# A change to a kernel

A Trainium2 kernel in raw Bass. Each change is traced through the code before it is run; then its result is given, and at the end why.

## The inputs

The reference program's inputs, by name, type and shape:

~~~text
L0_attn_x: float32 [8, 1024, 512]
L0_attn_Wq: float32 [512, 512]
L0_attn_bq: float32 [512]
L0_attn_Wk: float32 [512, 512]
L0_attn_bk: float32 [512]
L0_attn_Wv: float32 [512, 512]
L0_attn_bv: float32 [512]
L0_attn_Wo: float32 [512, 512]
L0_attn_bo: float32 [512]
L0_ffn_fast_b: float32 [16, 16]
L0_ffn_w_fc: float32 [2048, 512]
L0_ffn_w_proj: float32 [512, 2048]
L0_ffn_u: float32 [2048, 16]
L0_ffn_v: float32 [16, 512]
L0_ffn_gate: float32 []
~~~

## The kernel

This version passes the check below. Parts that the changes do not touch are left out, as marked.

~~~python
from contextlib import ExitStack
import concourse.bass as bass
from concourse import mybir
P = 128
BATCH, SEQ, D = 8, 1024, 512
HEADS, HD = 16, 32
HIDDEN, RANK = 2048, 16
WINDOW = 256
STEP = 256
TILES = STEP // P
PER_SEQ = SEQ // STEP
NSTEP = BATCH * PER_SEQ
KD = D // P
KH = HIDDEN // P
GROUP = P // HD
NGROUP = HEADS // GROUP
SLOTS = NGROUP * TILES * GROUP
NKC = WINDOW // P + 1
WIN = NKC * P
RING = 2 * STEP
ST = 3 * HD
HALF = GROUP * TILES // 2
KAPPA = 2.0 ** 15
QK_BITS = 11
LR = 6 * RANK
EXP_LN_SET = 6
EPS = 1e-5
XS = 2.0 ** 11
NEG = -1e38
F32, F16, BF16, U32 = mybir.dt.float32, mybir.dt.float16, mybir.dt.bfloat16, mybir.dt.uint32
ALU, ACT, AX = mybir.AluOpType, mybir.ActivationFunctionType, mybir.AxisListType
RADD, RMAX = bass.bass_isa.ReduceOp.add, bass.bass_isa.ReduceOp.max
A_STATS, A_NORM, XT_SLOT = {36: 0, 46: 1}, {38: 0, 48: 1}, {51: 0, 54: 1}
QK_SLOT = {27: (0, 0), 29: (0, 1), 31: (1, 0), 33: (1, 1), 39: (2, 0), 41: (2, 1), 47: (3, 0), 49: (3, 1)}
V_SLOT = {35: (0, 0), 37: (0, 1), 43: (1, 0), 45: (1, 1)}
QK_POS, V_POS = (2, 3, 5, 7), (4, 6)
STACK_SLOT = {21: 0, 29: 1, 37: 2, 45: 3}
X_SLOT = {24: 0}
XR_SLOT = {16: 0, 17: 1}
WO_SLOT = {18: (0, 0), 19: (0, 1), 21: (1, 0), 23: (1, 1)}
Y_NORM, B_STATS, B_NORM = {23: 0, 27: 1}, {25: 0, 29: 1}, {27: 0, 31: 1}
X2_SLOT = {28: 0, 32: 1}
Z_SLOT = {36: 0}
FF1_SLOT = {40 + 2 * m: m for m in range(8)}
FF2_PIECES = 4
FF2_SLOT = {56 + 2 * n: (n // 4, n % 4) for n in range(8)}
BEGIN, FIRST, DRAIN = -2, 5, 3
LAG_EXP, LAG_PARTS, LAG_SHIFT, LAG_PLACE = 1, 2, 3, 4
LAG_T, LAG_TEXP, LAG_MASK, LAG_PV, LAG_OT_HI, LAG_OT_LO = 12, 13, 14, 16, 17, 18
def need(eng, sem, value):
    if isinstance(value, int) and value <= 0:
        return
    eng.wait_ge(sem, value)
def settled_wait(eng, consts, sem, value):
    if not isinstance(value, int):
        value = eng.to_reg(value)
    eng.wait_ge(consts, 1)
    eng.wait_ge(sem, value)
class Iteration:
    def __init__(self, t, p):
        self.t, self.p = t, p
    def has(self, k):
        return not isinstance(self.t, int) or 0 <= self.t + k < NSTEP
    def step(self, k):
        return self.t + k, (self.p + k) % PER_SEQ
# ... lines 66 to 74 left out
def due(it, table, slot, lag, base):
    for back in range(3):
        entry = table.get(slot - lag + back * SLOTS)
        if entry is not None and it.has(base - back):
            yield (*it.step(base - back), entry)
def lagged(it, slot, lag):
    j = slot - lag
    back = 0 if j >= 0 else 1
    return (it.has(-back), *it.step(-back), j + back * SLOTS)
def block_of(j):
    return j // (TILES * GROUP), j // GROUP % TILES, j % GROUP
# ... lines 86 to 90 left out
def tiles_before(t, p):
    return t * 28 - (0, 12, 8, 4)[p]
def tiles_through(t, p, hg):
    if isinstance(t, int) and t < 0:
        return 0
    return tiles_before(t, p) + tile_of(p, 2 * GROUP * hg + 2 * GROUP - 1)[3] + 1
def batches_before(t, p):
    return t * 7 - (0, 3, 2, 1)[p]
def key_chunks(p, qc):
    c = p * TILES + qc
    return [(i, c - NKC + 1 + i) for i in range(NKC) if c - NKC + 1 + i >= 0]
def prepare(nc, A, W):
    with ExitStack() as ctx:
        def sb(name, shape, dt):
            return ctx.enter_context(nc.sbuf_tensor(name, shape, dt))
        def sem(name):
            return ctx.enter_context(nc.semaphore(name))
        NSTAGE = 6
        stage = [sb(f"stage{i}", [P, 4 * D], F32) for i in range(NSTAGE)]
        NS = 4
        s_hi = [sb(f"s_hi{i}", [P, 4 * D], F16) for i in range(NS)]
        s_lo = [sb(f"s_lo{i}", [P, 4 * D], F16) for i in range(NS)]
        junk = [sb(f"junk{i}", [P, 4 * D], F16) for i in range(2)]
        idb = sb("idb", [P, P], BF16)
        u_in = sb("u_in", [P, KH, RANK], F32)
        u_sc = sb("u_sc", [P, KH, RANK], F32)
        u_r = sb("u_r", [P, KH, RANK], F32)
        u_part = sb("u_part", [P, 3, KH, RANK], BF16)
# ... lines 119 to 144 left out
        ps = [ctx.enter_context(nc.psum_tensor(f"pp{i}", [P, 512], F32)) for i in range(4)]
# ... lines 146 to 148 left out
        s_pool = sem("pool_ready")
# ... lines 150 to 163 left out
        NW = 4
        def piece(n):
            return stage[n % NSTAGE][:, :]
        def wait_loaded(eng, n):
            eng.wait_ge(loaded[n % NSTAGE], 16 * (n // NSTAGE + 1))
        @block.sync
        def _(sp):
            for n, a in enumerate(src):
                if n == 2:
                    sp.dma_start(u_in[:], A["u"].rearrange("(m p) r -> p m r", p=P)).then_inc(s_small, 16)
                    sp.dma_start(v_in[:], A["v"]).then_inc(s_small, 16)
                    with nc.allow_non_contiguous_dma(reason="256 words"):
                        sp.dma_start(fbT[:], A["fast_b"].rearrange("a r -> r a")).then_inc(s_small, 16)
                        sp.dma_start(bqk[:, 0, :], A["bq"].rearrange("(c p) -> p c", p=P)).then_inc(s_small, 16)
                        sp.dma_start(bqk[:, 1, :], A["bk"].rearrange("(c p) -> p c", p=P)).then_inc(s_small, 16)
                    sp.dma_start(gate[:], A["gate"].rearrange("(a b) -> a b", a=1).to_broadcast([P, 1])).then_inc(s_small, 16)
                    sp.dma_start(W["bv"][:], A["bv"].rearrange("(a d) -> a d", a=1).to_broadcast([P, D])).then_inc(s_small, 16)
                    sp.dma_start(W["bo"][:], A["bo"].rearrange("(a d) -> a d", a=1).to_broadcast([P, D])).then_inc(s_small, 16)
                if n >= NSTAGE:
                    sp.wait_ge(s_hi_done, n - NSTAGE + 1)
                d = piece(n).rearrange("p (c i) -> p c i", c=a.shape[1])
                sp.dma_start(d, a).then_inc(loaded[n % NSTAGE], 16)
        @block.gpsimd
        def _(g):
            g.memset(W["idf"][:], 0.0)
            g.memset(W["mask"][:], 0.0)
            g.memset(W["one"][:], 1.0)
            g.memset(W["nhalf"][:], -0.5).then_inc(W["consts"], 1)
            g.memset(W["zsel"][:], -1.0)
            g.memset(W["ksel"][:], 0.0)
            g.memset(W["parts"][:], 0.0)
            g.memset(pow_ex[:], 0.5).then_inc(s_pool, 1)
            g.wait_ge(s_pool, 1)
            g.affine_select(out=W["idf"][:], in_=W["idf"][:], compare_op=ALU.not_equal, fill=1.0, base=0,
                            pattern=[[-1, P]], channel_multiplier=1)
            m0, m2 = W["mask"][:, 0:P], W["mask"][:, WIN - P:WIN]
            g.affine_select(out=m0, in_=m0, compare_op=ALU.is_gt, fill=NEG, base=0,
                            pattern=[[1, P]], channel_multiplier=-1)
            g.affine_select(out=m2, in_=m2, compare_op=ALU.is_ge, fill=NEG, base=0,
                            pattern=[[-1, P]], channel_multiplier=1)
            for col, group in ((0, 3), (1, 5)):
                zs = W["zsel"][:, col:col + 1]
                last = g.affine_select(out=zs, in_=zs, compare_op=ALU.is_ge, fill=0.0, base=-group * RANK,
                                       pattern=[[0, 1]], channel_multiplier=1)
            last.then_inc(s_pool, 1)
            g.wait_ge(s_pool, 2)
            g.tensor_copy(W["idh"][:], W["idf"][:])
            g.tensor_copy(idb[:], W["idf"][:]).then_inc(s_pool, 1)
            for part in range(2):
                last = g.affine_select(out=W["ksel"][:], in_=W["ksel"][:], compare_op=ALU.not_equal, fill=KAPPA,
                                       base=-ST - part * GROUP, pattern=[[-1, GROUP]], channel_multiplier=1)
                last.then_inc(s_ksel, 1)
                g.wait_ge(s_ksel, part + 1)
            for h in range(HEADS):
                r = h % GROUP
                last = g.tensor_copy(W["QK3"][ST:P, h, 1:, :].rearrange("p b n -> p (b n)"),
                                     W["ksel"][ST:P, r:r + 1].to_broadcast([P - ST, RING]))
            last.then_inc(s_ksel, 1)
            g.wait_ge(s_ksel, 3)
            for n, (c0, c1) in enumerate(((0, 2), (2, 4), (4, 9))):
                g.wait_ge(s_red, n + 1)
                g.partition_all_reduce(redA[:, c0:c1], red[:, c0:c1], P, RMAX).then_inc(s_red_all, 1)
            g.wait_ge(s_red, 4)
            g.partition_all_reduce(vss[:, 1:2], vss[:, 0:1], P, RADD).then_inc(s_red_all, 1)
            g.wait_ge(s_bounds, 1)
            g.tensor_tensor(pow_out[:], pow_in[:], pow_ex[:], ALU.pow).then_inc(s_red_all, 1)
# ... lines 230 to 232 left out
        T_JOB = jobs.index(("t1", 0, 0))
        S2_JOB = jobs.index("s2")
        def owner(n):
            return "act" if jobs[n][0] in ("t1", "t2") or (jobs[n][0] == "w" and n % 2) else "dve"
        def rank(n):
            return sum(owner(k) == owner(n) for k in range(n + 1))
# ... lines 239 to 266 left out
        def _(pe):
            pe.wait_ge(s_pool, 3)
            for n, job in enumerate(jobs):
                if n >= 4:
                    pe.wait_ge(s_ev[owner(n - 4)], rank(n - 4))
                b = ps[n % 4]
                bh = b[:, :].bitcast(F16)
                if job == "vp":
                    pe.wait_ge(dch, 1)
                    for k in range(KD):
                        last = pe.matmul(b[:, k * LR:(k + 1) * LR], v_in[:, k * P:(k + 1) * P], fb6[:],
                                         start=True, stop=True)
                elif job == "s2":
                    pe.wait_ge(s_red, 5)
                    for c in range(KD):
                        last = pe.transpose(b[:, c * P:(c + 1) * P], s2c[:, c:c + 1].to_broadcast([P, P]),
                                            W["idf"][:])
                elif job[0] == "t1":
                    _, n4, h = job
                    pe.wait_ge(s_hi_done, NW + n4 + 1)
                    for k in range(KD):
                        for mm in range(2):
                            m = 2 * h + mm
                            last = pe.transpose(bh[:, k * 256 + mm * P:k * 256 + mm * P + P],
                                                s_hi[n4 % NS][:, m * D + k * P:m * D + k * P + P], W["idh"][:])
                elif job[0] == "t2":
                    _, c, h = job
                    pe.wait_ge(s_hi_done, NW + 4 + c + 1)
                    for m in range(8):
                        last = pe.transpose(bh[:, m * P:m * P + P],
                                            s_hi[c % NS][:, (8 * h + m) * P:(8 * h + m + 1) * P], W["idh"][:])
                elif job[0] == "u":
                    h = job[1]
                    pe.wait_ge(s_red, 6)
                    bb = b[:, :].bitcast(BF16)
                    for m in range(8):
                        last = pe.transpose(bb[0:LR, m * P:m * P + P], u_stack[:, 8 * h + m, :], idb[:])
                else:
                    _, w, c = job
                    pe.wait_ge(s_hi_done, w + 1)
                    for part, t in enumerate((s_hi, s_lo)):
                        for k in range(KD):
                            last = pe.transpose(bh[:, (part * KD + k) * P:(part * KD + k + 1) * P],
                                                t[w % NS][:, c * D + k * P:c * D + k * P + P], W["idh"][:])
                last.then_inc(s_pt, 1)
        @block.scalar
        def _(act):
            act.add_instruction(mybir.InstLoadActFuncSet(act_func_set_id=EXP_LN_SET, engine=act.engine,
                                                         name=nc.get_next_instruction_name(), ins=[], outs=[]))
            for w in range(NW):
                act.wait_ge(s_scales, w // 2 + 1)
                act.activation(s_hi[w][:], piece(w), ACT.Identity, scale=sW[:, w:w + 1]).then_inc(s_act_hi, 1)
            for m in range(8):
                n = NW + m
                s, w = (s1, 4) if m < 4 else (s2, 1)
                c0 = w * (m % 4)
                if m < 2:
                    evacuate(act, "act", 4 * m, 4 * m + 4)
                if m == 2:
                    evacuate(act, "act", 8, 16)
                wait_loaded(act, n)
                if m >= 2:
                    act.wait_ge(s_sums, m - 1)
                for c in range(w):
                    cols = slice(c * 4 * D // w, (c + 1) * 4 * D // w)
                    ins = act.activation(junk[m % 2][:, cols], piece(n)[:, cols], ACT.Abs,
                                         accum_out=s[:, c0 + c:c0 + c + 1])
                ins.then_inc(s_sums, 1)
                if m >= 2:
                    evacuate(act, "act", T_JOB + 2 * (m - 2), T_JOB + 2 * (m - 1))
            evacuate(act, "act", T_JOB + 12, T_JOB + 16)
# ... lines 338 to 340 left out
            def then(ins, sem=dch):
                count[sem.name] = count.get(sem.name, 0) + 1
                ins.then_inc(sem, 1)
                v.wait_ge(sem, count[sem.name])
# ... lines 345 to 454 left out
def steps(nc, A, W, out):
    with ExitStack() as ctx:
        def sb(name, shape, dt):
            return ctx.enter_context(nc.sbuf_tensor(name, shape, dt))
        def bank(name):
            return ctx.enter_context(nc.psum_tensor(name, [P, 512], F32))
        def sem(name):
            return ctx.enter_context(nc.semaphore(name))
        xa = sb("xa", [P, TILES, D], F32)
        xT = sb("xT", [P, 2, KD, STEP], F16)
        qk32 = sb("qk32", [P, 2, 2, STEP], F32)
        qkp = sb("qkp", [P, NGROUP, 2, 2, STEP], F16)
        QK3 = W["QK3"]
        Q3, K3 = QK3[:, :, 0, :], QK3[:, :, 1:, :].rearrange("p h b n -> p h (b n)")
        V = sb("V", [P, SEQ // P, D], F32)
        NSM, NPT = 4, 8
        Sm = sb("Sm", [P, NSM, WIN], F32)
        nmax = sb("nmax", [P, 2, TILES * GROUP], F32)
        sums = sb("sums", [P, 2, TILES * GROUP], F32)
# ... lines 474 to 478 left out
        PT = sb("PT", [P, NPT, 3, P], F32)
        OT = sb("OT", [P, 2, NGROUP, STEP], F16)
        yb = sb("yb", [P, TILES, D], F32)
        x1 = sb("x1", [P, 2, TILES, D], F32)
        x2T = sb("x2T", [P, 2, KD, STEP], F16)
# ... lines 484 to 495 left out
        Ab, Cb = bank("Ab"), bank("Cb")
        SHIFT = slice(2 * WIN, 2 * WIN + STEP)
        def shift_rows(j):
            return Sb[j % 2][:, :].bitcast(F16)[ST:P, SHIFT]
        names = """xa_in0 xa_in1 a_st a_mv a_ve a_rs a_xn a_xh
            A_full A_free  qk_hi_done qk_lo_done stacked0 stacked1 stacked2 stacked3
            S_full S_done S_exp lse_done isum_done shift_cd shift_a shift_b parts_hi parts_done shift_full shift_done
            T_full T_exp T_masked PV_done OT_hi OT_lo
            xr_in0 xr_in1 y_st y_mv y_ve y_rs y_n x1_done b_st b_mv b_ve b_rs b_xn b_xh
            C_full C_free z_hi z_r1 z_mid z_done F_full0 F_full1 F_free0 F_free1 r2_hi r2_sq r2_lo
            c_st c_mv c_ve c_rs c_n c_out stored0 stored1""".split()
        M = {n: sem(n) for n in names}
        NA = 8
        NC = 5
        NF = 5
        def xrow(ap, t, i):
            if isinstance(t, int):
                r0 = t * STEP + i * P
                return ap[r0:r0 + P, :]
            return ap[bass.ds(t * STEP + i * P, P), :]
        block = ctx.enter_context(nc.Block())
        @block.sync
        def _(sp):
            def load_x(t, i):
                need(sp, M["A_full"], (t - 1) * NA + i + 1)
                sp.dma_start(xa[:, i, :], xrow(A["x"], t, i)).then_inc(M[f"xa_in{i}"], 16)
            def stack(t, p, hg):
                ring = 1 + p % (RING // STEP)
                used = tiles_through(t - 1, (p - 1) % PER_SEQ, hg)
                if not isinstance(used, int):
                    used = sp.to_reg(used)
                sp.wait_ge(M["qk_hi_done"], t * NGROUP + hg + 1)
                sp.wait_ge(M["qk_lo_done"], t * NGROUP + hg + 1)
                need(sp, M["T_full"], used)
                for r in range(GROUP):
                    pieces = qkp[r * HD:(r + 1) * HD, hg].rearrange("p w a n -> p (w a) n")
                    for term, (qpart, kpart) in enumerate(((0, 0), (0, 1), (1, 0))):
                        kplace = 2 + kpart
                        sp.dma_start(QK3[term * HD:(term + 1) * HD, hg * GROUP + r, 0:ring + 1:ring],
                                     pieces[:, qpart:kplace + 1:kplace - qpart]).then_inc(M[f"stacked{hg}"], 16)
            def body(it):
                for s in range(SLOTS):
                    for t, p, _ in due(it, X_SLOT, s, 0, 3):
                        for i in range(TILES):
                            load_x(t, i)
                    for t, p, hg in due(it, STACK_SLOT, s, 0, 1):
                        stack(t, p, hg)
                    for t, p, (i, piece) in due(it, FF2_SLOT, s, 6, -1):
                        if piece == FF2_PIECES - 1:
                            sp.wait_ge(M["c_out"], t * TILES + i + 1)
                            sp.dma_start(xrow(out, t, i), yc[:, i, :]).then_inc(M[f"stored{i}"], 16)
                    for t, p, i in due(it, XR_SLOT, s, 0, -1):
                        need(sp, M["c_out"], (t - 2) * TILES + i + 1)
                        sp.dma_start(x1[:, p % 2, i, :], xrow(A["x"], t, i)).then_inc(M[f"xr_in{i}"], 16)
            for i in range(TILES):
                load_x(0, i)
            run_iterations(sp, body)
            for i in range(TILES):
                sp.wait_ge(M[f"stored{i}"], 16 * NSTEP)
        @block.tensor
        def _(pe):
# ... lines 557 to 598 left out
            def weighted_values(t, p, hg, half):
                n = tile_of(p, 8 * hg + half * GROUP + GROUP - 1)[3]
                pe.wait_ge(M["T_masked"], tiles_before(t, p) + n + 1)
                first = half == 0 or p == 0
                if first:
                    need(pe, M["OT_lo"], t * NGROUP + hg)
                pe.wait_ge(M["A_free"], t * NA + V_POS[1] + 1)
                c0 = (p - 1 + half) * TILES
                spans = ((c0 + 1, 1, 0, STEP), (c0, 0, 0, P)) if half == 0 else ((c0, 0, 0, STEP), (c0 + 1, 2, P, P))
                for k, (c, blk, q0, width) in enumerate(spans):
                    for r in range(GROUP):
                        h = hg * GROUP + r
                        src = PT[:, (n - GROUP + 1 + r) % NPT].rearrange("p b n -> p (b n)")
                        mm = pe.matmul(Ob[r * HD:(r + 1) * HD, q0:q0 + width], V[:, c, h * HD:(h + 1) * HD],
                                       src[:, blk * P:blk * P + width], start=(first and k == 0),
                                       stop=(half == 1 and k == 1), skip_group_check=True)
                mm.then_inc(M["PV_done"], 1)
            def product3(outp, a, b):
                n = 0
                for pa, pb in ((0, 0), (0, 1), (1, 0)):
                    for k in range(KD):
                        mm = pe.matmul(outp, a(pa, k), b(pb, k), start=(n == 0), stop=(n == 3 * KD - 1),
                                       skip_group_check=True)
                        n += 1
                return mm
            def a_transposes(t, i):
                need(pe, M["A_free"], t * NA + i)
                pe.wait_ge(M["a_xn"], t * TILES + i + 1)
                for k in range(KD):
                    mm = pe.transpose(Ab[:, k * P:(k + 1) * P], xa[:, i, k * P:(k + 1) * P], W["idf"][:])
                mm.then_inc(M["A_full"], 1)
            def values(t, i, half):
                if half == 0:
                    need(pe, M["A_free"], t * NA + V_POS[i])
                cols = slice(half * D // 2, (half + 1) * D // 2)
                mm = product3(Ab[:, cols], lambda a, k: xT[:, a, k, i * P:(i + 1) * P],
                              lambda a, k: W["w"][:, 2, a, k, cols])
                if half == 1:
                    mm.then_inc(M["A_full"], 1)
            def queries_keys(t, hg, w):
                if w == 0:
                    need(pe, M["A_free"], t * NA + QK_POS[hg])
                mm = product3(Ab[:, w * STEP:(w + 1) * STEP],
                              lambda a, k: W["w"][:, w, a, k, hg * P:(hg + 1) * P],
                              lambda a, k: xT[:, a, k, :])
                if w == 1:
                    mm.then_inc(M["A_full"], 1)
            def out_projection(t, i, half):
                if half == 0:
                    need(pe, M["z_r1"], t)
                    need(pe, M["C_free"], t * (NC - 1) + i)
                pe.wait_ge(M["OT_hi"], (t + 1) * NGROUP)
                pe.wait_ge(M["OT_lo"], (t + 1) * NGROUP)
                cols = slice(half * D // 2, (half + 1) * D // 2)
                mm = product3(Cb[:, cols], lambda a, k: OT[:, a, k, i * P:(i + 1) * P],
                              lambda a, k: W["w"][:, 3, a, k, cols])
                if half == 1:
                    mm.then_inc(M["C_full"], 1)
            def c_transposes(t, i):
                need(pe, M["C_free"], t * (NC - 1) + 2 + i)
                pe.wait_ge(M["b_xn"], t * TILES + i + 1)
                for k in range(KD):
                    mm = pe.transpose(Cb[:, k * P:(k + 1) * P], yb[:, i, k * P:(k + 1) * P], W["idf"][:])
                mm.then_inc(M["C_full"], 1)
            def low_rank(t):
                pe.wait_ge(M["C_free"], t * (NC - 1) + 2 * TILES)
                mm = product3(Cb[0:LR, 0:STEP], lambda a, k: W["v"][:, a, k, :], lambda a, k: x2T[:, a, k, :])
                mm.then_inc(M["C_full"], 1)
            def hidden(t, m):
                b = m % 2
                need(pe, M[f"F_free{b}"], t * NF + m // 2)
                for half in range(2):
                    mc = 2 * m + half
                    for k in range(KD):
                        for part in range(2):
                            pe.matmul(Fb[b][:, half * STEP:(half + 1) * STEP],
                                      W["t1"][:, k, mc * P:(mc + 1) * P], x2T[:, part, k, :],
                                      start=(half == 0 and k == 0 and part == 0), stop=False,
                                      skip_group_check=True)
            def hidden_low_rank(t, m):
                if m == 0:
                    pe.wait_ge(M["z_done"], t + 1)
                b = m % 2
                for half in range(2):
                    mc = 2 * m + half
                    mm = pe.matmul(Fb[b][:, half * STEP:(half + 1) * STEP], W["u"][:, mc * P:(mc + 1) * P],
                                   z6[:], start=False, stop=True, skip_group_check=True)
                mm.then_inc(M[f"F_full{b}"], 1)
# ... lines 687 to 701 left out
            def body(it):
                for s in range(SLOTS):
# ... lines 704 to 710 left out
                        weighted_values(t, p, i // 8, i // GROUP % 2)
                    for t, p, m in due(it, FF1_SLOT, s, 1, -1):
                        hidden_low_rank(t, m)
                    for t, p, i in due(it, XT_SLOT, s, 0, 3):
                        a_transposes(t, i)
                    for t, p, (i, half) in due(it, V_SLOT, s, 0, 2):
                        values(t, i, half)
                    for t, p, (hg, w) in due(it, QK_SLOT, s, 0, 2):
                        queries_keys(t, hg, w)
                    for t, p, (i, half) in due(it, WO_SLOT, s, 0, -1):
                        out_projection(t, i, half)
                    for t, p, i in due(it, X2_SLOT, s, 0, -1):
                        c_transposes(t, i)
                    for t, p, _ in due(it, Z_SLOT, s, 0, -1):
                        low_rank(t)
                    for t, p, m in due(it, FF1_SLOT, s, 0, -1):
# ... lines 727 to 734 left out
        def _(act):
# ... lines 736 to 756 left out
            def out_hi(t, p, hg):
                act.wait_ge(M["PV_done"], batches_before(t, p) + (2 * hg + 2 if p else hg + 1))
                need(act, M["C_full"], (t - 1) * NC + 2)
                act.activation(OT[:, 0, hg, :], Ob[:, 0:STEP], ACT.Copy).then_inc(M["OT_hi"], 1)
            def a_hi(t, i):
                act.wait_ge(M["A_full"], t * NA + i + 1)
                act.activation(xT[:, 0, :, i * P:(i + 1) * P], Ab[:, :].rearrange("p (k n) -> p k n", k=KD),
                               ACT.Copy).then_inc(M["a_xh"], 1)
            def qk_bias(t, hg):
                act.wait_ge(M["A_full"], t * NA + QK_POS[hg] + 1)
                need(act, M["qk_hi_done"], t * NGROUP + hg - 1)
                need(act, M["qk_lo_done"], t * NGROUP + hg - 1)
                act.activation(qk32[:, hg % 2, 0], Ab[:, 0:STEP], ACT.Identity, bias=W["bqs"][:, 0, hg:hg + 1],
                               scale=W["c"][:, 0:1])
                act.activation(qk32[:, hg % 2, 1], Ab[:, STEP:2 * STEP], ACT.Identity,
                               bias=W["bqs"][:, 1, hg:hg + 1], scale=W["c"][:, 1:2]).then_inc(M["A_free"], 1)
            def b_hi(t, i):
                act.wait_ge(M["C_full"], t * NC + 2 + i + 1)
                need(act, M["F_full1"], t * NF - 1)
                act.activation(x2T[:, 0, :, i * P:(i + 1) * P], Cb[:, :].rearrange("p (k n) -> p k n", k=KD),
                               ACT.Copy).then_inc(M["b_xh"], 1)
            def z_first(t):
                act.wait_ge(M["C_full"], t * NC + 5)
                act.activation(z_h[:], Cb[0:LR, 0:STEP], ACT.Copy).then_inc(M["z_hi"], 1)
            def z_second(t):
                act.wait_ge(M["z_r1"], t + 1)
                act.activation(z_m[:], z_r[:], ACT.Copy).then_inc(M["z_mid"], 1)
            def relu(t, m):
                b = m % 2
                act.wait_ge(M[f"F_full{b}"], t * NF + m // 2 + 1)
                need(act, M["r2_sq"], t * (KH // 2) + m - 1)
                for half in range(2):
                    ins = act.activation(r32[:, b, half * STEP:(half + 1) * STEP],
                                         Fb[b][:, half * STEP:(half + 1) * STEP], ACT.Relu,
                                         scale=W["c1"][:, 2 * m + half:2 * m + half + 1])
                ins.then_inc(M[f"F_free{b}"], 1)
            def square_hi(t, m):
                act.wait_ge(M[f"F_free{m % 2}"], t * NF + m // 2 + 1)
                need(act, M["F_full1"], t * NF)
                act.activation(r2[:, 0, 2 * m:2 * m + 2, :].rearrange("p m n -> p (m n)"), r32[:, m % 2],
                               ACT.Square).then_inc(M["r2_hi"], 1)
            def body(it):
                for s in range(SLOTS):
# ... lines 800 to 808 left out
                        relu(t, m)
                    for t, p, m in due(it, FF1_SLOT, s, 3, -1):
                        square_hi(t, m)
                    for t, p, i in due(it, XT_SLOT, s, 1, 3):
                        a_hi(t, i)
                    for t, p, i in due(it, X2_SLOT, s, 1, -1):
                        b_hi(t, i)
                    for t, p, (hg, w) in due(it, QK_SLOT, s, 1, 2):
                        if w == 1:
# ... lines 818 to 827 left out
        def _(v):
            def masked_scores(t, p, j):
                hg, qc, r = block_of(j)
                c0 = key_chunks(p, qc)[0][0] * P
                need(v, M["S_exp"], t * SLOTS + j - NSM + 1)
                if j % 8 == 0:
                    need(v, M["shift_a"], t * NGROUP + hg - 1)
                settled_wait(v, W["consts"], M["S_full"], t * SLOTS + j + 1)
                v.tensor_tensor_reduce(Sm[:, j % NSM, c0:WIN], Sb[j % 2][:, c0:WIN], W["mask"][:, c0:WIN],
                                       W["c"][:, 3:4], 3e38, ALU.add, ALU.min,
                                       nmax[:, hg % 2, j % 8:j % 8 + 1]).then_inc(M["S_done"], 1)
# ... lines 839 to 843 left out
            def out_lo(t, hg):
                v.wait_ge(M["OT_hi"], t * NGROUP + hg + 1)
                v.tensor_tensor(OT[:, 1, hg, :], Ob[:, 0:STEP], OT[:, 0, hg, :], ALU.subtract).then_inc(M["OT_lo"], 1)
            def ln_stats(k, row, x, n):
                v.bn_stats(lnst[:, row, :], x).then_inc(M[k + "_st"], 1)
                settled_wait(v, W["consts"], M[k + "_st"], n + 1)
                v.bn_aggr(lnmv[:, row, :], lnst[:, row, :]).then_inc(M[k + "_mv"], 1)
                v.wait_ge(M[k + "_mv"], n + 1)
# ... lines 852 to 857 left out
            def a_norm(t, i):
                n = t * TILES + i
                v.wait_ge(M["a_rs"], n + 1)
                v.tensor_scalar(xa[:, i, :], xa[:, i, :], lnmv[:, 0, 0:1], lnrs[:, 0, 0:1], ALU.subtract,
                                ALU.mult).then_inc(M["a_xn"], 1)
            def a_lo(t, i):
                v.wait_ge(M["a_xh"], t * TILES + i + 1)
                v.tensor_tensor(xT[:, 1, :, i * P:(i + 1) * P], Ab[:, :].rearrange("p (k n) -> p k n", k=KD),
                                xT[:, 0, :, i * P:(i + 1) * P], ALU.subtract).then_inc(M["A_free"], 1)
            def v_evacuate(t, p, i):
                v.wait_ge(M["A_full"], t * NA + V_POS[i] + 1)
                need(v, M["PV_done"], batches_before(t, p) - 16)
                v.scalar_tensor_tensor(V[:, p * TILES + i, :], Ab[:, :], W["c"][:, 2:3], W["bv"][:],
                                       ALU.mult, ALU.add).then_inc(M["A_free"], 1)
            def qk_hi(t, hg):
                v.wait_ge(M["A_free"], t * NA + QK_POS[hg] + 1)
                need(v, M[f"stacked{hg}"], t * 3 * GROUP * 16)
                v.tensor_copy(qkp[:, hg, :, 0], qk32[:, hg % 2]).then_inc(M["qk_hi_done"], 1)
            def y_evacuate(t, i):
                v.wait_ge(M["C_full"], t * NC + i + 1)
                need(v, M["C_full"], (t - 1) * NC + TILES + i + 1)
                v.scalar_tensor_tensor(yb[:, i], Cb[:, :], W["c"][:, 4:5], W["bo"][:], ALU.mult,
                                       ALU.add).then_inc(M["C_free"], 1)
            def y_stats(t, i):
                n = t * TILES + i
                v.wait_ge(M["C_free"], t * (NC - 1) + i + 1)
                ln_stats("y", 1, yb[:, i], n)
                v.tensor_scalar(lnve[:, 1, :], lnmv[:, 1, 1:2], EPS, None, ALU.add).then_inc(M["y_ve"], 1)
            def y_norm(t, i):
                n = t * TILES + i
                v.wait_ge(M["y_rs"], n + 1)
                v.tensor_scalar(yb[:, i], yb[:, i], lnmv[:, 1, 0:1], lnrs[:, 1, 0:1], ALU.subtract,
                                ALU.mult).then_inc(M["y_n"], 1)
# ... lines 891 to 896 left out
            def b_norm(t, p, i):
                n = t * TILES + i
                v.wait_ge(M["b_rs"], n + 1)
                v.tensor_scalar(yb[:, i], x1[:, p % 2, i, :], lnmv[:, 2, 0:1], lnrs[:, 2, 0:1], ALU.subtract,
                                ALU.mult).then_inc(M["b_xn"], 1)
            def b_lo(t, i):
                v.wait_ge(M["b_xh"], t * TILES + i + 1)
                v.tensor_tensor(x2T[:, 1, :, i * P:(i + 1) * P], Cb[:, :].rearrange("p (k n) -> p k n", k=KD),
                                x2T[:, 0, :, i * P:(i + 1) * P], ALU.subtract).then_inc(M["C_free"], 1)
            def z_rest(t):
                v.wait_ge(M["z_hi"], t + 1)
                need(v, M["z_done"], t)
                v.scalar_tensor_tensor(z_r[:], z_h[:], W["zsel"][0:LR, 0:1], Cb[0:LR, 0:STEP], ALU.mult,
                                       ALU.add).then_inc(M["z_r1"], 1)
# ... lines 911 to 920 left out
            def c_evacuate(t, i):
                v.wait_ge(M[f"F_full{i}"], (t + 1) * NF)
                need(v, M[f"stored{i}"], t * 16)
                v.tensor_tensor(yc[:, i, :], Fb[i][:, :], W["s2"][:], ALU.mult).then_inc(M[f"F_free{i}"], 1)
# ... lines 925 to 934 left out
            def body(it):
                for s in range(SLOTS):
# ... lines 937 to 939 left out
                    for t, p, (i, half) in due(it, V_SLOT, s, 1, 2):
                        if half == 1:
                            v_evacuate(t, p, i)
                    for t, p, i in due(it, XT_SLOT, s, 2, 3):
                        a_lo(t, i)
                    for t, p, i in due(it, X2_SLOT, s, 2, -1):
                        b_lo(t, i)
                    for t, p, (i, half) in due(it, WO_SLOT, s, 1, -1):
                        if half == 1:
# ... lines 949 to 988 left out
            def rstd(k, row, n):
                g.wait_ge(M[k + "_ve"], n + 1)
                g.tensor_tensor(lnrs[:, row, 0:1], lnve[:, row, :], W["nhalf"][:], ALU.pow).then_inc(M[k + "_rs"], 1)
# ... lines 992 to 1012 left out
                settled_wait(g, W["consts"], M["T_exp"], tiles_before(t, p) + n + 1)
# ... lines 1014 to 1020 left out
            def qk_lo(t, hg):
                g.wait_ge(M["qk_hi_done"], t * NGROUP + hg + 1)
                g.tensor_tensor(qkp[:, hg, :, 1], qk32[:, hg % 2], qkp[:, hg, :, 0],
                                ALU.subtract).then_inc(M["qk_lo_done"], 1)
# ... lines 1025 to 1028 left out
                g.tensor_tensor(x1[:, p % 2, i, :], yb[:, i], x1[:, p % 2, i, :], ALU.add).then_inc(M["x1_done"], 1)
# ... lines 1030 to 1033 left out
            def second_residual(t, p, i):
                n = t * TILES + i
                g.wait_ge(M["c_n"], n + 1)
                g.tensor_tensor(yc[:, i, :], yc[:, i, :], x1[:, p % 2, i, :], ALU.add).then_inc(M["c_out"], 1)
# ... lines 1038 to 1066 left out
def build(nc, A, out):
    with ExitStack() as ctx:
        def sb(name, shape, dt):
            return ctx.enter_context(nc.sbuf_tensor(name, shape, dt))
        W = {
# ... lines 1072 to 1076 left out
            "bo": sb("bo_rows", [P, D], F32), "bv": sb("bv_rows", [P, D], F32),
            "s2": sb("s2_rows", [P, D], F32),
            "mask": sb("mask", [P, WIN], F32),
            "idf": sb("idf", [P, P], F32), "idh": sb("idh", [P, P], F16),
            "nhalf": sb("nhalf", [P, 1], F32), "one": sb("one", [P, 1], F32), "zsel": sb("zsel", [P, 2], F32),
            "c": sb("scales", [P, 14], F32), "c1": sb("c1", [P, KH], F32),
            "bqs": sb("bqs", [P, 2, KD], F32),
# ... lines 1084 to 1086 left out
            "consts": ctx.enter_context(nc.semaphore("consts_ready")),
# ... lines 1088 to 1090 left out
def kernel(**inputs):
# ... lines 1092 to 1096 left out
    for name, a in inputs.items():
# ... lines 1098 to 1104 left out
        A[short] = nc.dram_tensor(f"in_{short}", a.shape, mybir.dt.from_np(a.dtype), kind="ExternalInput").ap()
    out = nc.dram_tensor("out_0", (BATCH * SEQ, D), F32, kind="ExternalOutput").ap()
# ... lines 1107 to 1110 left out
~~~

## The check

Each version is built for the chip and then run in the instruction-level simulator with its race detector on. The run must end, and the outputs must be finite and agree with the reference within bounds. A version can fail by a data race, a semaphore race, a deadlock, NaN or inf, wrong values, a read of memory that it has not written, or a refusal by the build. The simulator fills memory that was never written with NaN and refuses most reads of bytes that still belong to an earlier tile. The race detector takes semaphore waits and drains, with what follows from them, as order. Queue order serves between TensorE's matmuls and transposes, except in the row-tile case below; on another engine it does not order a compute instruction's write after an earlier compute instruction's read, whatever the distance. It also counts as data races, when nothing orders them, two engines on one PSUM bank and 32-partition quadrant, reads included; two matmuls from different row tiles of one tiling mode into one bank and quadrant; and two Pool instructions in which different Q7 cores both read or both write the same 16 partitions, the cores being counted from each operand's start partition. A wait on an engine's compute instruction covers its earlier compute instructions. Most reads of SBUF or PSUM bytes last written under another tensor's name are refused, padding included.

## Change 1, to the kernel above

~~~diff
--- before.py
+++ after.py
@@ -30,20 +30,20 @@
 F32, F16, BF16, U32 = mybir.dt.float32, mybir.dt.float16, mybir.dt.bfloat16, mybir.dt.uint32
 ALU, ACT, AX = mybir.AluOpType, mybir.ActivationFunctionType, mybir.AxisListType
 RADD, RMAX = bass.bass_isa.ReduceOp.add, bass.bass_isa.ReduceOp.max
-A_STATS, A_NORM, XT_SLOT = {36: 0, 46: 1}, {38: 0, 48: 1}, {51: 0, 54: 1}
+A_STATS, A_NORM, A_SPLIT = {36: 0, 46: 1}, {38: 0, 48: 1}, {48: 0, 52: 1}
 QK_SLOT = {27: (0, 0), 29: (0, 1), 31: (1, 0), 33: (1, 1), 39: (2, 0), 41: (2, 1), 47: (3, 0), 49: (3, 1)}
 V_SLOT = {35: (0, 0), 37: (0, 1), 43: (1, 0), 45: (1, 1)}
-QK_POS, V_POS = (2, 3, 5, 7), (4, 6)
-STACK_SLOT = {21: 0, 29: 1, 37: 2, 45: 3}
+QK_POS, V_POS = (0, 1, 3, 5), (2, 4)
+STACK_SLOT = {22: 0, 31: 1, 38: 2, 45: 3}
 X_SLOT = {24: 0}
 XR_SLOT = {16: 0, 17: 1}
 WO_SLOT = {18: (0, 0), 19: (0, 1), 21: (1, 0), 23: (1, 1)}
 Y_NORM, B_STATS, B_NORM = {23: 0, 27: 1}, {25: 0, 29: 1}, {27: 0, 31: 1}
-X2_SLOT = {28: 0, 32: 1}
-Z_SLOT = {36: 0}
-FF1_SLOT = {40 + 2 * m: m for m in range(8)}
+B_SPLIT = {28: 0, 32: 1}
+Z_SLOT = {37: 0}
+FF1_SLOT = {42 + 2 * m: m for m in range(8)}
 FF2_PIECES = 4
-FF2_SLOT = {56 + 2 * n: (n // 4, n % 4) for n in range(8)}
+FF2_SLOT = {58 + 2 * n: (n // 4, n % 4) for n in range(8)}
 BEGIN, FIRST, DRAIN = -2, 5, 3
 LAG_EXP, LAG_PARTS, LAG_SHIFT, LAG_PLACE = 1, 2, 3, 4
 LAG_T, LAG_TEXP, LAG_MASK, LAG_PV, LAG_OT_HI, LAG_OT_LO = 12, 13, 14, 16, 17, 18
@@ -112,6 +112,7 @@
         s_lo = [sb(f"s_lo{i}", [P, 4 * D], F16) for i in range(NS)]
         junk = [sb(f"junk{i}", [P, 4 * D], F16) for i in range(2)]
         idb = sb("idb", [P, P], BF16)
+        idf = sb("idf", [P, P], F32)
         u_in = sb("u_in", [P, KH, RANK], F32)
         u_sc = sb("u_sc", [P, KH, RANK], F32)
         u_r = sb("u_r", [P, KH, RANK], F32)
@@ -185,7 +186,7 @@
                 sp.dma_start(d, a).then_inc(loaded[n % NSTAGE], 16)
         @block.gpsimd
         def _(g):
-            g.memset(W["idf"][:], 0.0)
+            g.memset(idf[:], 0.0)
             g.memset(W["mask"][:], 0.0)
             g.memset(W["one"][:], 1.0)
             g.memset(W["nhalf"][:], -0.5).then_inc(W["consts"], 1)
@@ -194,7 +195,7 @@
             g.memset(W["parts"][:], 0.0)
             g.memset(pow_ex[:], 0.5).then_inc(s_pool, 1)
             g.wait_ge(s_pool, 1)
-            g.affine_select(out=W["idf"][:], in_=W["idf"][:], compare_op=ALU.not_equal, fill=1.0, base=0,
+            g.affine_select(out=idf[:], in_=idf[:], compare_op=ALU.not_equal, fill=1.0, base=0,
                             pattern=[[-1, P]], channel_multiplier=1)
             m0, m2 = W["mask"][:, 0:P], W["mask"][:, WIN - P:WIN]
             g.affine_select(out=m0, in_=m0, compare_op=ALU.is_gt, fill=NEG, base=0,
@@ -207,8 +208,8 @@
                                        pattern=[[0, 1]], channel_multiplier=1)
             last.then_inc(s_pool, 1)
             g.wait_ge(s_pool, 2)
-            g.tensor_copy(W["idh"][:], W["idf"][:])
-            g.tensor_copy(idb[:], W["idf"][:]).then_inc(s_pool, 1)
+            g.tensor_copy(W["idh"][:], idf[:])
+            g.tensor_copy(idb[:], idf[:]).then_inc(s_pool, 1)
             for part in range(2):
                 last = g.affine_select(out=W["ksel"][:], in_=W["ksel"][:], compare_op=ALU.not_equal, fill=KAPPA,
                                        base=-ST - part * GROUP, pattern=[[-1, GROUP]], channel_multiplier=1)
@@ -280,7 +281,7 @@
                     pe.wait_ge(s_red, 5)
                     for c in range(KD):
                         last = pe.transpose(b[:, c * P:(c + 1) * P], s2c[:, c:c + 1].to_broadcast([P, P]),
-                                            W["idf"][:])
+                                            idf[:])
                 elif job[0] == "t1":
                     _, n4, h = job
                     pe.wait_ge(s_hi_done, NW + n4 + 1)
@@ -461,13 +462,14 @@
         def sem(name):
             return ctx.enter_context(nc.semaphore(name))
         xa = sb("xa", [P, TILES, D], F32)
+        xs = sb("xs", [P, 2, D], F16)
         xT = sb("xT", [P, 2, KD, STEP], F16)
         qk32 = sb("qk32", [P, 2, 2, STEP], F32)
         qkp = sb("qkp", [P, NGROUP, 2, 2, STEP], F16)
         QK3 = W["QK3"]
         Q3, K3 = QK3[:, :, 0, :], QK3[:, :, 1:, :].rearrange("p h b n -> p h (b n)")
         V = sb("V", [P, SEQ // P, D], F32)
-        NSM, NPT = 4, 8
+        NSM, NPT = 3, 8
         Sm = sb("Sm", [P, NSM, WIN], F32)
         nmax = sb("nmax", [P, 2, TILES * GROUP], F32)
         sums = sb("sums", [P, 2, TILES * GROUP], F32)
@@ -497,16 +499,16 @@
         SHIFT = slice(2 * WIN, 2 * WIN + STEP)
         def shift_rows(j):
             return Sb[j % 2][:, :].bitcast(F16)[ST:P, SHIFT]
-        names = """xa_in0 xa_in1 a_st a_mv a_ve a_rs a_xn a_xh
+        names = """xa_in0 xa_in1 a_st a_mv a_ve a_rs a_xn a_xh a_xl xT_in0 xT_in1 x2T_in0 x2T_in1
             A_full A_free  qk_hi_done qk_lo_done stacked0 stacked1 stacked2 stacked3
             S_full S_done S_exp lse_done isum_done shift_cd shift_a shift_b parts_hi parts_done shift_full shift_done
             T_full T_exp T_masked PV_done OT_hi OT_lo
-            xr_in0 xr_in1 y_st y_mv y_ve y_rs y_n x1_done b_st b_mv b_ve b_rs b_xn b_xh
+            xr_in0 xr_in1 y_st y_mv y_ve y_rs y_n x1_done b_st b_mv b_ve b_rs b_xn b_xh b_xl
             C_full C_free z_hi z_r1 z_mid z_done F_full0 F_full1 F_free0 F_free1 r2_hi r2_sq r2_lo
             c_st c_mv c_ve c_rs c_n c_out stored0 stored1""".split()
         M = {n: sem(n) for n in names}
-        NA = 8
-        NC = 5
+        NA = 6
+        NC = 3
         NF = 5
         def xrow(ap, t, i):
             if isinstance(t, int):
@@ -517,8 +519,26 @@
         @block.sync
         def _(sp):
             def load_x(t, i):
-                need(sp, M["A_full"], (t - 1) * NA + i + 1)
+                need(sp, M["a_xl"], (t - 1) * TILES + i + 1)
                 sp.dma_start(xa[:, i, :], xrow(A["x"], t, i)).then_inc(M[f"xa_in{i}"], 16)
+            def turn_x(t, i):
+                split, used = t * TILES + i + 1, t * NA
+                if not isinstance(t, int):
+                    split, used = sp.to_reg(split), sp.to_reg(used)
+                sp.wait_ge(W["consts"], 1)
+                sp.wait_ge(M["a_xl"], split)
+                need(sp, M["A_full"], used)
+                sp.dma_start(xT[:, :, :, i * P:(i + 1) * P].rearrange("p a k n -> p (a k) n"),
+                             xs[:].rearrange("p a d -> p (a d)"), transpose=True).then_inc(M[f"xT_in{i}"], 16)
+            def turn_x2(t, i):
+                split, used = t * TILES + i + 1, t * NF - 1
+                if not isinstance(t, int):
+                    split, used = sp.to_reg(split), sp.to_reg(used)
+                sp.wait_ge(W["consts"], 1)
+                sp.wait_ge(M["b_xl"], split)
+                need(sp, M["F_full1"], used)
+                sp.dma_start(x2T[:, :, :, i * P:(i + 1) * P].rearrange("p a k n -> p (a k) n"),
+                             xs[:].rearrange("p a d -> p (a d)"), transpose=True).then_inc(M[f"x2T_in{i}"], 16)
             def stack(t, p, hg):
                 ring = 1 + p % (RING // STEP)
                 used = tiles_through(t - 1, (p - 1) % PER_SEQ, hg)
@@ -538,6 +558,10 @@
                     for t, p, _ in due(it, X_SLOT, s, 0, 3):
                         for i in range(TILES):
                             load_x(t, i)
+                    for t, p, i in due(it, A_SPLIT, s, 2, 3):
+                        turn_x(t, i)
+                    for t, p, i in due(it, B_SPLIT, s, 2, -1):
+                        turn_x2(t, i)
                     for t, p, hg in due(it, STACK_SLOT, s, 0, 1):
                         stack(t, p, hg)
                     for t, p, (i, piece) in due(it, FF2_SLOT, s, 6, -1):
@@ -621,15 +645,10 @@
                                        skip_group_check=True)
                         n += 1
                 return mm
-            def a_transposes(t, i):
-                need(pe, M["A_free"], t * NA + i)
-                pe.wait_ge(M["a_xn"], t * TILES + i + 1)
-                for k in range(KD):
-                    mm = pe.transpose(Ab[:, k * P:(k + 1) * P], xa[:, i, k * P:(k + 1) * P], W["idf"][:])
-                mm.then_inc(M["A_full"], 1)
             def values(t, i, half):
                 if half == 0:
                     need(pe, M["A_free"], t * NA + V_POS[i])
+                    pe.wait_ge(M[f"xT_in{i}"], (t + 1) * 16)
                 cols = slice(half * D // 2, (half + 1) * D // 2)
                 mm = product3(Ab[:, cols], lambda a, k: xT[:, a, k, i * P:(i + 1) * P],
                               lambda a, k: W["w"][:, 2, a, k, cols])
@@ -638,6 +657,8 @@
             def queries_keys(t, hg, w):
                 if w == 0:
                     need(pe, M["A_free"], t * NA + QK_POS[hg])
+                    pe.wait_ge(M["xT_in0"], (t + 1) * 16)
+                    pe.wait_ge(M["xT_in1"], (t + 1) * 16)
                 mm = product3(Ab[:, w * STEP:(w + 1) * STEP],
                               lambda a, k: W["w"][:, w, a, k, hg * P:(hg + 1) * P],
                               lambda a, k: xT[:, a, k, :])
@@ -646,7 +667,7 @@
             def out_projection(t, i, half):
                 if half == 0:
                     need(pe, M["z_r1"], t)
-                    need(pe, M["C_free"], t * (NC - 1) + i)
+                    need(pe, M["C_free"], t * TILES + i)
                 pe.wait_ge(M["OT_hi"], (t + 1) * NGROUP)
                 pe.wait_ge(M["OT_lo"], (t + 1) * NGROUP)
                 cols = slice(half * D // 2, (half + 1) * D // 2)
@@ -654,14 +675,10 @@
                               lambda a, k: W["w"][:, 3, a, k, cols])
                 if half == 1:
                     mm.then_inc(M["C_full"], 1)
-            def c_transposes(t, i):
-                need(pe, M["C_free"], t * (NC - 1) + 2 + i)
-                pe.wait_ge(M["b_xn"], t * TILES + i + 1)
-                for k in range(KD):
-                    mm = pe.transpose(Cb[:, k * P:(k + 1) * P], yb[:, i, k * P:(k + 1) * P], W["idf"][:])
-                mm.then_inc(M["C_full"], 1)
             def low_rank(t):
-                pe.wait_ge(M["C_free"], t * (NC - 1) + 2 * TILES)
+                pe.wait_ge(M["C_free"], (t + 1) * TILES)
+                pe.wait_ge(M["x2T_in0"], (t + 1) * 16)
+                pe.wait_ge(M["x2T_in1"], (t + 1) * 16)
                 mm = product3(Cb[0:LR, 0:STEP], lambda a, k: W["v"][:, a, k, :], lambda a, k: x2T[:, a, k, :])
                 mm.then_inc(M["C_full"], 1)
             def hidden(t, m):
@@ -711,16 +728,12 @@
                         weighted_values(t, p, i // 8, i // GROUP % 2)
                     for t, p, m in due(it, FF1_SLOT, s, 1, -1):
                         hidden_low_rank(t, m)
-                    for t, p, i in due(it, XT_SLOT, s, 0, 3):
-                        a_transposes(t, i)
                     for t, p, (i, half) in due(it, V_SLOT, s, 0, 2):
                         values(t, i, half)
                     for t, p, (hg, w) in due(it, QK_SLOT, s, 0, 2):
                         queries_keys(t, hg, w)
                     for t, p, (i, half) in due(it, WO_SLOT, s, 0, -1):
                         out_projection(t, i, half)
-                    for t, p, i in due(it, X2_SLOT, s, 0, -1):
-                        c_transposes(t, i)
                     for t, p, _ in due(it, Z_SLOT, s, 0, -1):
                         low_rank(t)
                     for t, p, m in due(it, FF1_SLOT, s, 0, -1):
@@ -759,9 +772,12 @@
                 need(act, M["C_full"], (t - 1) * NC + 2)
                 act.activation(OT[:, 0, hg, :], Ob[:, 0:STEP], ACT.Copy).then_inc(M["OT_hi"], 1)
             def a_hi(t, i):
-                act.wait_ge(M["A_full"], t * NA + i + 1)
-                act.activation(xT[:, 0, :, i * P:(i + 1) * P], Ab[:, :].rearrange("p (k n) -> p k n", k=KD),
-                               ACT.Copy).then_inc(M["a_xh"], 1)
+                act.wait_ge(M["a_xn"], t * TILES + i + 1)
+                if i == 0:
+                    need(act, M["x2T_in1"], (t - 3) * 16)
+                else:
+                    act.wait_ge(M["xT_in0"], (t + 1) * 16)
+                act.activation(xs[:, 0, :], xa[:, i, :], ACT.Copy).then_inc(M["a_xh"], 1)
             def qk_bias(t, hg):
                 act.wait_ge(M["A_full"], t * NA + QK_POS[hg] + 1)
                 need(act, M["qk_hi_done"], t * NGROUP + hg - 1)
@@ -771,12 +787,14 @@
                 act.activation(qk32[:, hg % 2, 1], Ab[:, STEP:2 * STEP], ACT.Identity,
                                bias=W["bqs"][:, 1, hg:hg + 1], scale=W["c"][:, 1:2]).then_inc(M["A_free"], 1)
             def b_hi(t, i):
-                act.wait_ge(M["C_full"], t * NC + 2 + i + 1)
-                need(act, M["F_full1"], t * NF - 1)
-                act.activation(x2T[:, 0, :, i * P:(i + 1) * P], Cb[:, :].rearrange("p (k n) -> p k n", k=KD),
-                               ACT.Copy).then_inc(M["b_xh"], 1)
+                act.wait_ge(M["b_xn"], t * TILES + i + 1)
+                if i == 0:
+                    act.wait_ge(M["xT_in1"], (min(t + 4, NSTEP) if isinstance(t, int) else t + 4) * 16)
+                else:
+                    act.wait_ge(M["x2T_in0"], (t + 1) * 16)
+                act.activation(xs[:, 0, :], yb[:, i], ACT.Copy).then_inc(M["b_xh"], 1)
             def z_first(t):
-                act.wait_ge(M["C_full"], t * NC + 5)
+                act.wait_ge(M["C_full"], (t + 1) * NC)
                 act.activation(z_h[:], Cb[0:LR, 0:STEP], ACT.Copy).then_inc(M["z_hi"], 1)
             def z_second(t):
                 act.wait_ge(M["z_r1"], t + 1)
@@ -809,9 +827,9 @@
                         relu(t, m)
                     for t, p, m in due(it, FF1_SLOT, s, 3, -1):
                         square_hi(t, m)
-                    for t, p, i in due(it, XT_SLOT, s, 1, 3):
+                    for t, p, i in due(it, A_SPLIT, s, 0, 3):
                         a_hi(t, i)
-                    for t, p, i in due(it, X2_SLOT, s, 1, -1):
+                    for t, p, i in due(it, B_SPLIT, s, 0, -1):
                         b_hi(t, i)
                     for t, p, (hg, w) in due(it, QK_SLOT, s, 1, 2):
                         if w == 1:
@@ -829,7 +847,7 @@
             def masked_scores(t, p, j):
                 hg, qc, r = block_of(j)
                 c0 = key_chunks(p, qc)[0][0] * P
-                need(v, M["S_exp"], t * SLOTS + j - NSM + 1)
+                need(v, M["S_exp"], t * SLOTS + j - (1 if j < SLOTS % NSM else NSM - 1))
                 if j % 8 == 0:
                     need(v, M["shift_a"], t * NGROUP + hg - 1)
                 settled_wait(v, W["consts"], M["S_full"], t * SLOTS + j + 1)
@@ -862,8 +880,7 @@
                                 ALU.mult).then_inc(M["a_xn"], 1)
             def a_lo(t, i):
                 v.wait_ge(M["a_xh"], t * TILES + i + 1)
-                v.tensor_tensor(xT[:, 1, :, i * P:(i + 1) * P], Ab[:, :].rearrange("p (k n) -> p k n", k=KD),
-                                xT[:, 0, :, i * P:(i + 1) * P], ALU.subtract).then_inc(M["A_free"], 1)
+                v.tensor_tensor(xs[:, 1, :], xa[:, i, :], xs[:, 0, :], ALU.subtract).then_inc(M["a_xl"], 1)
             def v_evacuate(t, p, i):
                 v.wait_ge(M["A_full"], t * NA + V_POS[i] + 1)
                 need(v, M["PV_done"], batches_before(t, p) - 16)
@@ -875,12 +892,11 @@
                 v.tensor_copy(qkp[:, hg, :, 0], qk32[:, hg % 2]).then_inc(M["qk_hi_done"], 1)
             def y_evacuate(t, i):
                 v.wait_ge(M["C_full"], t * NC + i + 1)
-                need(v, M["C_full"], (t - 1) * NC + TILES + i + 1)
                 v.scalar_tensor_tensor(yb[:, i], Cb[:, :], W["c"][:, 4:5], W["bo"][:], ALU.mult,
                                        ALU.add).then_inc(M["C_free"], 1)
             def y_stats(t, i):
                 n = t * TILES + i
-                v.wait_ge(M["C_free"], t * (NC - 1) + i + 1)
+                v.wait_ge(M["C_free"], t * TILES + i + 1)
                 ln_stats("y", 1, yb[:, i], n)
                 v.tensor_scalar(lnve[:, 1, :], lnmv[:, 1, 1:2], EPS, None, ALU.add).then_inc(M["y_ve"], 1)
             def y_norm(t, i):
@@ -901,8 +917,7 @@
                                 ALU.mult).then_inc(M["b_xn"], 1)
             def b_lo(t, i):
                 v.wait_ge(M["b_xh"], t * TILES + i + 1)
-                v.tensor_tensor(x2T[:, 1, :, i * P:(i + 1) * P], Cb[:, :].rearrange("p (k n) -> p k n", k=KD),
-                                x2T[:, 0, :, i * P:(i + 1) * P], ALU.subtract).then_inc(M["C_free"], 1)
+                v.tensor_tensor(xs[:, 1, :], yb[:, i], xs[:, 0, :], ALU.subtract).then_inc(M["b_xl"], 1)
             def z_rest(t):
                 v.wait_ge(M["z_hi"], t + 1)
                 need(v, M["z_done"], t)
@@ -940,9 +955,9 @@
                     for t, p, (i, half) in due(it, V_SLOT, s, 1, 2):
                         if half == 1:
                             v_evacuate(t, p, i)
-                    for t, p, i in due(it, XT_SLOT, s, 2, 3):
+                    for t, p, i in due(it, A_SPLIT, s, 1, 3):
                         a_lo(t, i)
-                    for t, p, i in due(it, X2_SLOT, s, 2, -1):
+                    for t, p, i in due(it, B_SPLIT, s, 1, -1):
                         b_lo(t, i)
                     for t, p, (i, half) in due(it, WO_SLOT, s, 1, -1):
                         if half == 1:
@@ -1077,7 +1092,7 @@
             "bo": sb("bo_rows", [P, D], F32), "bv": sb("bv_rows", [P, D], F32),
             "s2": sb("s2_rows", [P, D], F32),
             "mask": sb("mask", [P, WIN], F32),
-            "idf": sb("idf", [P, P], F32), "idh": sb("idh", [P, P], F16),
+            "idh": sb("idh", [P, P], F16),
             "nhalf": sb("nhalf", [P, 1], F32), "one": sb("one", [P, 1], F32), "zsel": sb("zsel", [P, 2], F32),
             "c": sb("scales", [P, 14], F32), "c1": sb("c1", [P, KH], F32),
             "bqs": sb("bqs", [P, 2, KD], F32),
~~~

### Trace

1. Hunks in order.
 - Constants: `XT_SLOT`/`X2_SLOT` become `A_SPLIT = {48: 0, 52: 1}` and `B_SPLIT = {28: 0, 32: 1}`; `QK_POS`/`V_POS` renumbered; `STACK_SLOT`, `Z_SLOT`, `FF1_SLOT`, `FF2_SLOT` shifted.
 - `prepare`: `idf` becomes a local fp32 tensor (memset, affine_select, two copies, the s2 transpose).
 - `steps`: new `xs` [P,2,512] F16; `NSM` 4→3; six new semaphores; `NA` 8→6, `NC` 5→3.
 - SP: `load_x` waits `a_xl`; new `turn_x`, `turn_x2` transposing DMAs write xT, x2T.
 - PE: both transpose functions go; `values`, `queries_keys`, `low_rank` wait on the DMAs; C_free counts change.
 - ACT: `a_hi`, `b_hi` write `xs[:, 0]`; `z_first` count. DVE: `a_lo`, `b_lo` write `xs[:, 1]`; `masked_scores` count; `y_evacuate` loses a wait.
 - `build`: `W["idf"]` removed.

2. Space. xs adds 2*512*2 = 2048 B per partition. Sm loses 384*4 = 1536 B, and W["idf"] loses 512 B. The steps total changes by 0. In prepare the 512 B only move. Six more semaphores make 75 names in `steps`, against the 256 on the core, of which some are reserved.

3. idf. Its printed uses in `prepare` are all renamed: Pool writes it, waits s_pool between steps, and PE waits `s_pool, 3` at the start. Whether left-out transposes in `steps` use `W["idf"]` cannot be seen (scores_transposed, shift_transposes); no printed line does.

4. Slot arithmetic. SLOTS = 4*2*4 = 32. `due` folds slot 48 into slot 16 of the iteration with step T+2. So in iteration T: ACT a_hi(T+2,0) at slot 16, DVE a_lo at 17, SP turn at 18; i=1 at 20, 21, 22. b_hi(T-1,0) at 28, 29, 30; b_hi(T-2,1) at 0, 1, 2. First trip T=-2 gives a(0) at slot 16, after the explicit `load_x(0, i)`.

5. Is the DMA transpose legal and right? It is issued from SP, F16, 128 partitions, into SBUF; the destination column offset is 0 or 256 B, so 32-byte aligned. The Trainium skill's DMA page asks for exactly these. Shapes: source [128, 1024], destination [128, 8, 128], with strides a = 1024 and k = 256, so (a k) merges. Block c = a*4+k takes xs columns c*128.., which is part a, columns k*128..: the layout `product3` reads. Only SP issues printed transposes, so there is a single stream, and the page says a transpose beside ordinary DMAs needs nothing. The accepted three-dimensional form is the builder's affair.

6. xs reuse, middle trip. a_hi(T+2,0) follows b(T-2,1), and `need(act, M["x2T_in1"], (t - 3) * 16)` with t=T+2 asks (T-1)*16, the count after step T-2: exact. a_hi(t,1) waits xT_in0 (t+1)*16. b_hi(T-1,0) follows a(T+2,1); `t + 4` asks (T+3)*16: exact. b_hi(t,1) waits x2T_in0. Each DMA itself waited a_xl or b_xl, so DVE's read of xs[:, 0] is covered too, and DVE writes xs[:, 1] after a_xh or b_xh.

7. First trips: for t=1, `(t - 3) * 16` is -32, so `need` returns with no wait. Can a_hi(1,0) overwrite xs while turn_x(0,1) still reads it? a_hi(1,0) is at T=-1 slot 16. Before it on ACT, at T=-2 slot 30, qk_bias(0,0) waits A_full >= 1, and that matmul waited `xT_in1` >= 16 on PE. The DMA is therefore complete. t=2 and t=3 are closed by qk_bias(t-1,0) in the same way. t=4 waits 16, from b(0,1). Last trips: b_hi(31,0) waits min(35,32)*16 = 512, the final count.

8. xT and x2T overwrite. turn_x(t) waits A_full >= 6t, all six groups of step t-1; the last, slot 49, falls on slot 17 and the turn on 18. turn_x2(t) waits F_full1 >= 5t-1: the fourth F1 increment of step t-1 is hidden_low_rank m=7, later on PE than low_rank and every hidden. At t=0 the values 0 and -1 are skipped.

9. Counters. PE order by slot is qk0 27/29, qk1 31/33, V0 35/37, qk2 39/41, V1 43/45, qk3 47/49: positions 0,1,2,3,4,5 match QK_POS and V_POS. A_free grows by 4 (ACT) plus 2 (DVE) = 6, each gated by the previous one. C_full: two projections and low_rank = 3; z_first waits 3(t+1). C_free: only y_evacuate, 2 per step; low_rank waits 2(t+1). out_projection also waits z_r1 >= t, after both readers of Cb. out_hi's `(t - 1) * NC + 2` is still the second projection.

10. yb. The removed C_full wait protected yb from reads by c_transposes. Now ACT b_hi and DVE b_lo read it, and DVE queue order does not order y_evacuate's write after b_lo's read. Does another line? y_evacuate waits C_full >= 3t+i+1; PE's low_rank(t-1), count 3t, waited x2T_in0 and x2T_in1 at 16t; those DMAs waited b_xl. So both reads precede the write.

11. xa. `load_x(t,i)` waits a_xl (t-1)*2+i+1, from a_lo, itself after a_xh. Both readers are done.

12. Sm with three slots. j=0 reuses slot 0 of previous j=30, needing 32t-1; `j - 1` gives it. j=1 follows j=31, needing 32t: given. j=2 follows j=29, needing 32t-2, and gets the stricter 32t, reached by ACT one slot after j=31. j>=3 needs 32t+j-2: given. exponentials is left out, so its index cannot be checked.

13. Deadlock. SP slot 18 needs PE 17 and DVE 17; ACT 20 needs SP 18; PE 27 needs SP 22; ACT 28 needs SP 22; SP 30 needs DVE 29 and PE 25; ACT 0 needs SP 30; SP 2 needs DVE 1; PE 5 needs SP 2; ACT 16 needs SP 2. Stacks: hg 0 needs T through lag 12, slot 19, stack at 22; hg 1 slot 27, stack 31; hg 2 slot 3, stack 6; hg 3 slot 11, stack 13. Each precedes the scores that use it (slots 0, 8, 16, 24). FF2 ends at 72; its SP lag 6 gives slot 14 with back 2, within three drain iterations and before XR at 16. Every wait points backwards.

14. Semaphore races. Could turn_x(t+1,0) raise xT_in0 before a waiter for (t+1)*16? It needs A_full 6(t+1) from PE and a_xl from a later ACT a_hi, so both waiters have passed. x2T_in is alike through F_full1 and b_xl.

15. Forecast: no fault was found. The riskiest access is the shared xs being overwritten by a_hi in the first trips, closed by qk_bias's A_full wait; next is yb, closed by low_rank's x2T_in waits. Residual doubt is the builder's handling of the three-dimensional transpose and the unseen uses of `W["idf"]`. A pass is expected.

Verdict before the run: it passes the check (chance of passing: 83 in 100).

### Result

The version passed the check.

## Why change 1 passed

A near version failed with a data race:

~~~text
RaceCondition: Single-core race (core 0)
WRITE(Sm) without proper synchronization with prior op WRITE(Sm) which is Activation instruction #118, but this WRITE is only synchronized with Activation instructions through #117.
Prior Instruction I-11800 : ACT Activation wait:S[S_done]>=31 out=[dt.float32@Sm_set+128:[[1152, 128], [1, 256]], dt.float32@sums_set+14:[[16, 128], [1, 1]]] in=[dt.float32@Sm_set+128:[[1152, 128], [1, 256]], dt.float32@nmax_set+14:[[16, 128], [1, 1]], -1, 0] func=ActivationFunctionType.Exp  update:S[S_exp]++1
[cut]
~~~

From that version to this one:

~~~diff
--- before.py
+++ after.py
@@ -848,5 +848,5 @@
                 hg, qc, r = block_of(j)
                 c0 = key_chunks(p, qc)[0][0] * P
-                need(v, M["S_exp"], t * SLOTS + j - NSM + 1)
+                need(v, M["S_exp"], t * SLOTS + j - (1 if j < SLOTS % NSM else NSM - 1))
                 if j % 8 == 0:
                     need(v, M["shift_a"], t * NGROUP + hg - 1)
~~~

The easiest place to break is the score ring `Sm`. `NSM` drops to 3, and `SLOTS` is 32, so the ring does not close at a step's end: `SLOTS % NSM` is 2. With `j % NSM` restarting each step, j=0 reuses the slot of the previous step's j=30, and j=1 that of j=31.

The near version waits `t * SLOTS + j - NSM + 1`. At t=1, j=0 that is 30, which covers exponentials 0 to 29 only. The message's Activation instruction waits `S[S_done]>=31`, so it is j=30. It works in place on `Sm_set+128`, which is slot 0 from column 128, with a row of 1152 = 3*384 elements. The detector finds the new write ordered only through #117, one short of #118. The write is likely `masked_scores` at t=1, j=0, since the message does not print the second instruction.

The passing line subtracts 1 for j below 2, giving 31 and 32 at t=1; j=2 gets 32, where 30 would do; from j=3 it gives 32t+j-2, exactly enough. The rule comes from the message: a write must be ordered after the earlier write to those bytes. The overview skill page adds that engines synchronise only through semaphores, so unordered access is a real hazard. The near version on a chip is not run.

The trace in hindsight. The forecast was right. Step 12 decided it: it ran j=0, 1, 2 and the rest through the three-slot ring and found each count sufficient, which is where the near version failed. Step 15 named `xs` and `yb` as riskiest instead; steps 6, 7 and 10 close those with waits that recount correctly. Step 12 could not see the exponentials' index; the near version's message shows j=30 in slot 0, as assumed. Step 3 (unseen uses of `W["idf"]`) and step 13 (tile order and drain trips) rested partly on left-out lines, and step 5 on the builder's form of the transpose; the pass settles them for the check, not for a chip.

To carry over. When a ring's slot count changes so that it no longer divides the number of items in a step, and the slot index restarts each step, recompute the reuse wait for the first items of the next step, not only for a middle one.
